# A change to a kernel

A Trainium2 kernel in Tile for eight cores. Each change is traced through the code before it is run; then its result is given, and at the end why.

## The inputs

From the reference program:

~~~python
kernel_name = 'mk_vit_tower_postln_d1_tok_img512_r4_aa7d07'
~~~

The reference program's inputs, by name, type and shape, before any split over the cores:

~~~text
x: bfloat16 [8, 32, 32, 29]
L0_tok_W: bfloat16 [29, 128]
L0_attn_Wl: bfloat16 [16, 128, 128]
L0_attn_bl: bfloat16 [16, 128]
L0_attn_Wq: bfloat16 [16, 128, 32]
L0_attn_Wk: bfloat16 [16, 128, 32]
L0_attn_Wv: bfloat16 [16, 128, 32]
L0_attn_Wo: bfloat16 [128, 512]
L0_attn_bo: bfloat16 [128]
L0_ffn_Wq: bfloat16 [128, 1024]
L0_ffn_bq: bfloat16 [1024]
L0_ffn_keys: bfloat16 [8, 2, 64, 64]
L0_ffn_w_down: bfloat16 [4096, 128]
L0_ffn_w_up: bfloat16 [4096, 128]
~~~

## The kernel

This version passes the check below.

~~~python
import heapq
import itertools
import math
import numpy as np
import concourse.bass as bass
from concourse import mybir
from concourse.masks import make_identity
from concourse.kernels.custom_comms.mesh import tile_mesh_allgather_device
PIECES = ((0, 6), (6, 7), (7, 8))
BF = mybir.dt.bfloat16
F16 = mybir.dt.float16
F32 = mybir.dt.float32
AL = mybir.AluOpType
ACTF = mybir.ActivationFunctionType
AX = mybir.AxisListType
NB = 8
SHIFT = 25.0
def input_shard_spec():
    return {"x": (("core_a", "core_b", "hbm"), None, None, None)}
def _pe_table():
    pos = np.arange(2048, dtype=np.float32)[:, None]
    div = np.exp(np.arange(0, 128, 2, dtype=np.float32) * (-math.log(10000.0) / 128))
    pe = np.zeros((2048, 128), np.float32)
    pe[:, 0::2] = np.sin(pos * div)
    pe[:, 1::2] = np.cos(pos * div)
    return np.ascontiguousarray(pe[:1024])
def kernel(tc, ins, outs):
    nc = tc.nc
    out = outs[0]
    pe_d = nc.inline_tensor(_pe_table(), name="pe_table")
    with tc.tile_pool(name="const", bufs=1) as cp, \
         tc.tile_pool(name="attn", bufs=2) as ap, \
         tc.tile_pool(name="psS", bufs=2, space=bass.MemoryType.PSUM) as psS, \
         tc.tile_pool(name="psO", bufs=1, space=bass.MemoryType.PSUM) as psO:
      fins = [cp.tile([128, 128 * (b - a) + (2 if a == 0 else 0)], BF, name=f"fin{a}") for a, b in PIECES]
      every = [cp.tile([128, 8, 128 * (b - a) + (2 if a == 0 else 0)], BF, name=f"every{a}") for a, b in PIECES]
      nc.gpsimd.memset(fins[0][:, 768:770], 0.0)
      def fin_at(blk):
          for (a, b), t in zip(PIECES, fins):
              if a <= blk < b:
                  return t[:, 128 * (blk - a):128 * (blk - a) + 128]
      def gather(i):
          a, b = PIECES[i]
          tile_mesh_allgather_device(tc, every[i][:], fins[i][:], "R p f -> S p R f", replica_groups=[list(range(8))])
      def store(i):
          a, b = PIECES[i]
          if b - a == 1:
              nc.sync.dma_start(out=out.rearrange("r (k p) d -> p r k d", p=128)[:, :, a], in_=every[i][:, :, 0:128])
          else:
              for r in range(8):
                  nc.sync.dma_start(out=out[r].rearrange("(k p) d -> p k d", p=128)[:, a:b], in_=every[i][:, r, 0:128 * (b - a)].rearrange("p (k d) -> p k d", k=b - a))
      KT = cp.tile([128, 4, 1024], F16, name="KT")
      V = cp.tile([128, NB, 16, 33], F16, name="V")
      Qbd = [cp.tile([128, 4, 4, 128], F16, name=f"Qbd{i}") for i in range(2)]
      rall = cp.tile([128, NB, 16], F32, name="rall")
      cand = [cp.tile([128, 8, 4, 8], F32, name=f"cand{i}") for i in range(2)]
      wdT = cp.tile([128, 32, 128], BF, name="wdT")
      BTbd = cp.tile([128, 4, 32, 64], BF, name="BTbd")
      PS = {}
      def mps(name):
          pool, tag = PS["pool"]
          return pool.tile([128, 512], F32, name=name, tag=tag)
      def mpq(name):
          pool, tag = PS["poolq"]
          return pool.tile([128, 512], F32, name=name, tag=tag)
      with tc.tile_pool(name="pro", bufs=1) as pro, \
           tc.tile_pool(name="psP", bufs=5, space=bass.MemoryType.PSUM) as psP:
        PS["pool"] = PS["poolq"] = (psP, "p")
        x_sb = pro.tile([128, NB, 29], BF, name="x_sb")
        nc.sync.dma_start(out=x_sb[:], in_=ins["x"].rearrange("b h w f -> (b h w) f").rearrange("(k p) f -> p k f", p=128))
        W_sb = pro.tile([29, 128], BF, name="W_sb")
        nc.scalar.dma_start(out=W_sb[:], in_=ins["L0_tok_W"][:, :])
        pe_sb = pro.tile([128, NB, 128], F32, name="pe_sb")
        pe_r = pe_d[:, :].rearrange("(k p) d -> p k d", p=128)
        nc.scalar.dma_start(out=pe_sb[:, 0:2], in_=pe_r[:, 0:2])
        Wl_sb = pro.tile([128, 16, 128], BF, name="Wl_sb")
        wqkv_sb = pro.tile([128, 16, 3, 32], BF, name="wqkv_sb")
        Wl_r = ins["L0_attn_Wl"].rearrange("h o i -> o h i")
        nc.sync.dma_start(out=Wl_sb[:, 0:8, :], in_=Wl_r[:, 0:8, :])
        for i, nm in enumerate(("Wq", "Wk", "Wv")):
            (nc.scalar, nc.sync, nc.scalar)[i].dma_start(out=wqkv_sb[:, :, i, :], in_=ins["L0_attn_" + nm].rearrange("h i d -> i h d"))
        nc.sync.dma_start(out=Wl_sb[:, 8:16, :], in_=Wl_r[:, 8:16, :])
        bl_sb = pro.tile([16, 128], BF, name="bl_sb")
        nc.sync.dma_start(out=bl_sb[:], in_=ins["L0_attn_bl"][:, :])
        nc.scalar.dma_start(out=pe_sb[:, 2:8], in_=pe_r[:, 2:8])
        Wo_sb = pro.tile([128, 512], BF, name="Wo_sb")
        nc.sync.dma_start(out=Wo_sb[:], in_=ins["L0_attn_Wo"][:, :])
        bo_sb = pro.tile([1, 128], BF, name="bo_sb")
        nc.sync.dma_start(out=bo_sb[:], in_=ins["L0_attn_bo"].rearrange("(o m) -> o m", o=1))
        Wq2_sb = pro.tile([128, 1024], BF, name="Wq2_sb")
        nc.sync.dma_start(out=Wq2_sb[:], in_=ins["L0_ffn_Wq"][:, :])
        bq_sb = pro.tile([8, 128], BF, name="bq_sb")
        nc.sync.dma_start(out=bq_sb[:], in_=ins["L0_ffn_bq"].rearrange("(h x) -> h x", h=8))
        keys_sb = pro.tile([64, 8, 2, 64], BF, name="keys_sb")
        nc.sync.dma_start(out=keys_sb[:], in_=ins["L0_ffn_keys"].rearrange("h p n c -> n h p c"))
        wd_sb = pro.tile([128, 32, 128], BF, name="wd_sb")
        wu_sb = cp.tile([128, 32, 128], BF, name="wu_sb")
        for nm, t in (("w_down", wd_sb), ("w_up", wu_sb)):
            v = ins["L0_ffn_" + nm].rearrange("(i jh j) d -> jh i j d", i=64, jh=2)
            for jh in range(2):
                nc.sync.dma_start(out=t[64 * jh:64 * jh + 64, :, :], in_=v[jh])
        idb = cp.tile([128, 128], BF, name="idb")
        make_identity(nc, idb[:])
        idh = cp.tile([128, 128], F16, name="idh")
        nc.vector.tensor_copy(out=idh[:], in_=idb[:])
        onec = cp.tile([128, 1], BF, name="onec")
        nc.vector.memset(onec[:], 1.0)
        ones = cp.tile([1, 128], F16, name="ones")
        nc.vector.memset(ones[:], 1.0)
        cmask = cp.tile([128, 4, 128], F16, name="cmask")
        nc.gpsimd.memset(cmask[:], 0.0)
        nc.gpsimd.affine_select(out=cmask[:], in_=cmask[:], pattern=[[0, 4], [1, 128]], compare_op=AL.is_ge, fill=-60000.0, base=0, channel_multiplier=-1)
        nc.scalar.preload_act_table_set("natural_log_exp_and_others")
        for q in Qbd:
            nc.gpsimd.memset(q[:].rearrange("p a b c -> p (a b c)").bitcast(F32), 0.0)
        nc.gpsimd.memset(V[:, :, :, 32:33], 1.0)
        for c in cand:
            nc.gpsimd.memset(c[:], -3.0e38)
        xT = pro.tile([29, NB, 128], BF, name="xT")
        pxt = mps("pxt")
        pxtv = pxt[:].bitcast(BF).rearrange("p (k t) -> p k t", k=NB)
        for k in range(NB):
            nc.tensor.transpose(pxtv[0:29, k, :], x_sb[:, k, :], idb[:])
        nc.vector.tensor_copy(out=xT[:], in_=pxtv[0:29])
        h0 = cp.tile([128, NB, 128], F32, name="h0")
        h0h = pro.tile([128, NB, 128], F16, name="h0h")
        h0T = cp.tile([128, NB, 128], F16, name="h0T")
        pht = mps("pht")
        phtv = pht[:].bitcast(F16).rearrange("p (k t) -> p k t", k=NB)
        def embed(a, b):
            n = b - a
            pe_ps = mps("pemb")
            pv = pe_ps[:, 0:128 * n].rearrange("p (k d) -> p k d", k=n)
            for k in range(n):
                nc.tensor.matmul(pv[:, k, :], lhsT=xT[:, a + k, :], rhs=W_sb[:], start=True, stop=True)
            nc.vector.tensor_tensor(out=h0[:, a:b, :], in0=pv, in1=pe_sb[:, a:b, :], op=AL.add)
            nc.scalar.copy(out=h0h[:, a:b, :], in_=h0[:, a:b, :])
            for k in range(a, b):
                nc.tensor.transpose(phtv[:, k, :], h0h[:, k, :], idh[:])
            nc.vector.tensor_copy(out=h0T[:, a:b], in_=phtv[:, a:b])
        embed(0, 2)
        blT = pro.tile([128, 16], BF, name="blT")
        pbl = mps("pbl")
        nc.tensor.transpose(pbl[:, 0:8].bitcast(BF), bl_sb[:], idb[0:16, 0:16])
        nc.vector.tensor_copy(out=blT[:], in_=pbl[:, 0:8].bitcast(BF))
        M_sb = cp.tile([128, 3, 16, 32], F16, name="M_sb")
        for h0_ in range(0, 16, 5):
            n = min(5, 16 - h0_)
            pf = mps("pfold")
            for k in range(n):
                h = h0_ + k
                nc.tensor.matmul(pf[:, 96 * k:96 * k + 96], lhsT=Wl_sb[:, h, :], rhs=wqkv_sb[:, h].rearrange("p a b -> p (a b)"), start=True, stop=True)
            (nc.scalar.copy if h0_ % 2 else nc.vector.tensor_copy)(out=M_sb[:, :, h0_:h0_ + n, :].rearrange("p a h d -> p h a d"),
                           in_=pf[:, 0:96 * n].rearrange("p (h a d) -> p h a d", h=n, a=3))
        bcol = cp.tile([128, 2, 4], F16, name="bcol")
        pb = mps("pbcol")
        for a, w in ((0, 0), (1, 2)):
            for h in range(16):
                r = 32 * (h % 4)
                nc.tensor.matmul(pb[r:r + 32, 4 * a + h // 4:4 * a + h // 4 + 1], lhsT=wqkv_sb[:, h, w, :], rhs=blT[:, h:h + 1], start=True, stop=True, tile_position=(0, r))
        nc.vector.tensor_copy(out=bcol[:].rearrange("p a g -> p (a g)"), in_=pb[:, 0:8])
        Mf = M_sb[:].rearrange("p a h d -> p a (h d)")
        def qkv(b):
            lx = h0T[:, b, :]
            ps = {}
            def q0():
                ps[0] = mpq("pQ")
                for g in range(4):
                    nc.tensor.matmul(ps[0][:, 128 * g:128 * g + 128], lhsT=Mf[:, 0, 128 * g:128 * g + 128], rhs=lx, start=True, stop=True)
            def q1():
                QT = ap.tile([128, 4, 128], F16, name="QT", tag="QT")
                nc.vector.tensor_tensor(out=QT[:], in0=ps[0][:].rearrange("p (g s) -> p g s", g=4), in1=bcol[:, 0, :].unsqueeze(2).broadcast_to([128, 4, 128]), op=AL.add)
                for h in range(4):
                    nc.sync.dma_start(out=Qbd[b % 2][32 * h:32 * h + 32, :, h, :], in_=QT[32 * h:32 * h + 32])
            def k0():
                ps[1] = mpq("pK")
                for g in range(4):
                    nc.tensor.matmul(ps[1][:, 128 * g:128 * g + 128], lhsT=Mf[:, 1, 128 * g:128 * g + 128], rhs=lx, start=True, stop=True)
            def k1():
                nc.scalar.copy(out=KT[:, :, 128 * b:128 * b + 128], in_=ps[1][:].rearrange("p (g s) -> p g s", g=4))
            def v0():
                ps[2] = mpq("pV")
                nc.tensor.matmul(ps[2][:], lhsT=lx, rhs=Mf[:, 2, :], start=True, stop=True)
            def v1():
                nc.scalar.copy(out=V[:, b, :, 0:32], in_=ps[2][:].rearrange("p (h d) -> p h d", h=16))
            return [q0, q1, k0, k1, v0, v1]
        for f in qkv(0):
            f()
        embed(2, 5)
        embed(5, 8)
        for f in qkv(1):
            f()
        WoT = cp.tile([128, 4, 128], BF, name="WoT")
        pwo = mps("pwo")
        pwov = pwo[:, 0:256].bitcast(BF).rearrange("p (c m) -> p c m", c=4)
        for c in range(4):
            nc.tensor.transpose(pwov[:, c, :], Wo_sb[:, 128 * c:128 * c + 128], idb[:])
        nc.vector.tensor_copy(out=WoT[:], in_=pwov)
        pbo = mps("pbo")
        for c in range(4):
            nc.tensor.matmul(pbo[0:1, 0:128], lhsT=bcol[:, 1, c:c + 1], rhs=WoT[:, c, :], start=(c == 0), stop=False)
        nc.tensor.matmul(pbo[0:1, 0:128], lhsT=ones[:, 0:1], rhs=bo_sb[:], start=False, stop=True)
        bo2 = cp.tile([1, 128], F16, name="bo2")
        nc.vector.tensor_copy(out=bo2[:], in_=pbo[0:1, 0:128])
        WqT = pro.tile([128, 8, 128], BF, name="WqT")
        pq = mps("pwq")
        pqv = pq[:].bitcast(BF).rearrange("p (h d) -> p h d", h=8)
        for h in range(8):
            nc.tensor.transpose(pqv[:, h, :], Wq2_sb[:, 128 * h:128 * h + 128], idb[:])
        nc.scalar.copy(out=WqT[:], in_=pqv)
        keysT = pro.tile([128, 8, 2, 64], BF, name="keysT")
        nc.gpsimd.memset(keysT[:], 0.0)
        pk = mps("pkeys")
        pkv = pk[:, 0:256].bitcast(BF).rearrange("p (h n) -> p h n", h=8)
        for h in range(8):
            nc.tensor.transpose(pkv[:, h, :], keys_sb[:, h].rearrange("n p c -> n (p c)"), idb[0:64, 0:64])
        for p in range(2):
            nc.vector.tensor_copy(out=keysT[64 * p:64 * p + 64, :, p, :], in_=pkv[64 * p:64 * p + 64])
        bqT = pro.tile([128, 8], BF, name="bqT")
        pbq = mps("pbq")
        nc.tensor.transpose(pbq[:, 0:4].bitcast(BF), bq_sb[:], idb[0:8, 0:8])
        nc.vector.tensor_copy(out=bqT[:], in_=pbq[:, 0:4].bitcast(BF))
        M2 = cp.tile([128, 2, 8, 64], F16, name="M2")
        B2 = cp.tile([1, 2, 8, 64], F16, name="B2")
        for g in range(2):
            pm = mps("pm2")
            pb = mps("pb2")
            for k in range(4):
                h = 4 * g + k
                rhs = keysT[:, h].rearrange("p a n -> p (a n)")
                nc.tensor.matmul(pm[:, 128 * k:128 * k + 128], lhsT=WqT[:, h, :], rhs=rhs, start=True, stop=True)
                nc.tensor.matmul(pb[0:1, 128 * k:128 * k + 128], lhsT=bqT[:, h:h + 1], rhs=rhs, start=True, stop=True)
            nc.scalar.copy(out=M2[:, :, 4 * g:4 * g + 4, :].rearrange("p a h n -> p h a n"), in_=pm[:].rearrange("p (h a n) -> p h a n", h=4, a=2))
            nc.vector.tensor_copy(out=B2[:, :, 4 * g:4 * g + 4, :].rearrange("p a h n -> p h a n"), in_=pb[0:1].rearrange("p (h a n) -> p h a n", h=4, a=2))
        M2f = M2[:].rearrange("p a h n -> p a (h n)")
        B2f = B2[:].rearrange("p a h n -> p a (h n)")
        def wd_transposes():
            for c in range(4):
                pw = mps("pwd")
                pwv = pw[:].bitcast(BF).rearrange("p (j e) -> p j e", j=8)
                for j in range(8):
                    nc.tensor.transpose(pwv[:, j, :], wd_sb[:, 8 * c + j, :], idb[:])
                nc.vector.tensor_copy(out=wdT[:, 8 * c:8 * c + 8, :], in_=pwv)
        wd_transposes()
        nc.gpsimd.memset(BTbd[:].rearrange("p a b c -> p (a b c)").bitcast(F32), 0.0)
      with tc.tile_pool(name="work", bufs=2, reuse_waits="tile") as wp, \
           tc.tile_pool(name="psU", bufs=1, space=bass.MemoryType.PSUM, reuse_waits="tile") as psU, \
           tc.tile_pool(name="psI", bufs=3, space=bass.MemoryType.PSUM, reuse_waits="tile") as psI, \
           tc.tile_pool(name="psM", bufs=1, space=bass.MemoryType.PSUM, reuse_waits="tile") as psM:
        PS["pool"] = (psM, "m")
        PS["poolq"] = (psI, "i")
        hall = cp.tile([128, NB, 128], F32, name="hall")
        FS = {}
        timeline = []
        count = itertools.count()
        def at(pos, fn):
            heapq.heappush(timeline, (pos, next(count), fn))
        def ln_stats(src):
            stt = ap.tile([128, 6], F32, name="bst", tag="bst")
            nc.vector.bn_stats(out=stt[:], in_=src[:])
            mv = ap.tile([128, 2], F32, name="mv", tag="mv")
            nc.vector.bn_aggr(out=mv[:], in_=stt[:])
            return mv
        def ln_rstd(mv):
            rs = ap.tile([128, 1], F32, name="rs", tag="rs")
            nc.scalar.activation(out=rs[:], in_=mv[:, 1:2], func=ACTF.Ln, bias=1e-5)
            nc.scalar.activation(out=rs[:], in_=rs[:], func=ACTF.Exp, scale=-0.5)
            return rs
        def ln_apply(src, mv, rs, dst):
            nc.vector.tensor_scalar(out=dst, in0=src[:], scalar1=mv[:, 0:1], scalar2=rs[:], op0=AL.subtract, op1=AL.mult)
        A0 = [0.0]
        for b in range(NB):
            A0.append(A0[-1] + max(0.5, 4 * (b + 1) / 20))
        LATE = [0.24] * (NB - 2) + [0.16, 0.08]
        D0 = [A0[b + 1] - A0[b] for b in range(NB)]
        SAFE = {}
        O = [A0[1]]
        for b in range(1, NB):
            O.append(max(A0[b + 1], O[-1] + 1))
        def attn(b, safe=False):
            L = {}
            Ps = {}
            po = {}
            pss_ = {}
            def s_exp(g, tb):
                ps = psS.tile([128, 512], F32, name="ps", tag="s")
                nc.tensor.matmul(ps[:], lhsT=KT[:, g, 128 * tb:128 * tb + 128], rhs=Qbd[b % 2][:, g].rearrange("p h s -> p (h s)"), start=True, stop=(tb != b and not safe))
                if tb == b:
                    nc.tensor.matmul(ps[:], lhsT=idh[:], rhs=cmask[:].rearrange("p h s -> p (h s)"), start=False, stop=not safe)
                if safe:
                    nc.tensor.matmul(ps[:], lhsT=SAFE["ones"][:], rhs=SAFE["md"][:, g].rearrange("p h s -> p (h s)"), start=False, stop=True)
                pss_[g, tb] = ps
            def s_e(g, tb):
                ps = pss_[g, tb]
                P = ap.tile([128, 4, 128], BF, name="P", tag="P", bufs=20)
                nc.scalar.activation(out=P[:], in_=ps[:].rearrange("p (h s) -> p h s", h=4), func=ACTF.Exp, bias=0.0 if safe else -SHIFT)
                Ps[g, tb] = P
            def pv(g, h):
                hf = g // 2
                if g == 0 and h == 0:
                    L["On"] = ap.tile([128, 16, 32], F16, name="On", tag="On")
                if g % 2 == 0 and h == 0:
                    po[hf] = psO.tile([128, 8, 33], F32, name="po", tag="o")
                hh = 4 * g + h
                for tb in range(b + 1):
                    nc.tensor.matmul(po[hf][:, hh % 8, :], lhsT=Ps[g, tb][:, h, :], rhs=V[:, tb, hh, :], start=(tb == 0), stop=(tb == b))
            def norm(hf):
                r = rall[:, b, 8 * hf:8 * hf + 8]
                nc.vector.reciprocal(out=r, in_=po[hf][:, :, 32])
                nc.vector.tensor_tensor(out=L["On"][:, 8 * hf:8 * hf + 8, :], in0=po[hf][:, :, 0:32], in1=r.unsqueeze(2).broadcast_to([128, 8, 32]), op=AL.mult)
            a, dur = A0[b], D0[b]
            n = 4 * (b + 1)
            order = list(range(b, -1, -1))
            for g in range(4):
                for k, tb in enumerate(order):
                    pos = a + dur * (g * (b + 1) + k + 0.3) / n
                    at(pos, lambda g=g, tb=tb: s_exp(g, tb))
                    at(pos + min(0.04, 1.1 * dur / n), lambda g=g, tb=tb: s_e(g, tb))
                for h in range(4):
                    at(a + dur * 0.25 * (g + 1) + 0.05 + min(0.045, 0.045 * dur) * h, lambda g=g, h=h: pv(g, h))
                if g % 2:
                    at(a + dur * 0.25 * (g + 1) + 0.05 + min(0.18, 0.18 * dur), lambda g=g: norm(g // 2))
            def t0():
                L["pt"] = mps("pOT")[:, 0:256].bitcast(F16).rearrange("p (c s) -> p c s", c=4)
                Onf = L["On"][:].rearrange("p h d -> p (h d)")
                for c in range(4):
                    nc.tensor.transpose(L["pt"][:, c, :], Onf[:, 128 * c:128 * c + 128], idh[:])
            def t1():
                L["OT"] = ap.tile([128, 4, 128], F16, name="OT", tag="OT", bufs=1)
                nc.scalar.copy(out=L["OT"][:], in_=L["pt"])
            def t2():
                py = L["py"] = mps("py")
                for c in range(4):
                    nc.tensor.matmul(py[:, 0:128], lhsT=L["OT"][:, c, :], rhs=WoT[:, c, :], start=(c == 0), stop=False)
                nc.tensor.matmul(py[:, 0:128], lhsT=ones[:], rhs=bo2[:], start=False, stop=True)
            def t3():
                hres = L["hres"] = ap.tile([128, 128], F32, name="hres", tag="hres")
                nc.vector.tensor_tensor(out=hres[:], in0=L["py"][:, 0:128], in1=h0[:, b, :], op=AL.add)
                L["mv"] = ln_stats(hres)
            def t4():
                L["rs"] = ln_rstd(L["mv"])
            def t5():
                ln_apply(L["hres"], L["mv"], L["rs"], hall[:, b, :])
            for pos, fn in ((1.27, t0), (1.33, t1), (1.38, t2), (1.44, t3), (1.50, t4), (1.56, t5)):
                at(O[b] - 1 + pos, fn)
        def f1(b):
            fs = FS[b] = {"hT": wp.tile([128, 128], F16, name="hT", tag="hT", bufs=3),
                          "AT": wp.tile([128, 32, 64], BF, name="AT", tag="AT"),
                          "BT": wp.tile([128, 32, 64], BF, name="BT", tag="BT")}
            h = hall[:, b, :]
            s = wp.tile([128, 2, 8, 64], F32, name="s", tag="sc", bufs=1)
            sf = s[:].rearrange("p a h n -> p a (h n)")
            st = wp.tile([128, 2, 8, 8], F32, name="st", tag="st", bufs=1)
            s1t, s2t = st[:, 0], st[:, 1]
            c = cand[b % 2]
            top = wp.tile([128, 8, 8], F32, name="top", tag="top", bufs=1)
            ex = wp.tile([128, 8, 8], F32, name="ex", tag="ex", bufs=1)
            Z = wp.tile([128, 8], F32, name="Z", tag="Z", bufs=1)
            off = wp.tile([128, 2, 8], F32, name="off", tag="off", bufs=1)
            ab = wp.tile([128, 2, 8], F32, name="ab", tag="ab", bufs=1)
            ta = wp.tile([128, 8], F32, name="ta", tag="ta", bufs=1)
            thr = wp.tile([128, 2, 8, 2], F32, name="thr", tag="thr", bufs=1)
            d = wp.tile([128, 2, 8, 64], F32, name="d", tag="d", bufs=1)
            e = wp.tile([128, 2, 8, 64], BF, name="e", tag="e", bufs=1)
            A = wp.tile([128, 4, 8, 64], BF, name="A", tag="A", bufs=1)
            B = wp.tile([128, 4, 8, 64], BF, name="B", tag="B")
            dA = wp.tile([128, 4, 8, 64], BF, name="dA", tag="dA", bufs=1)
            dB = wp.tile([128, 4, 8, 64], BF, name="dB", tag="dB", bufs=1)
            lt = wp.tile([128, 8, 64], BF, name="lt", tag="lt", bufs=1)
            e1, e2 = e[:, 0], e[:, 1]
            def bc_s(p):
                return s[:, p].unsqueeze(1).broadcast_to([128, 2, 8, 64])
            def bc_v(v):
                return v.rearrange("p h r -> p r h").unsqueeze(3).broadcast_to([128, 2, 8, 64])
            hh = wp.tile([128, 128], F16, name="hh", tag="hh")
            T = {}
            def c0():
                nc.vector.tensor_copy(out=hh[:], in_=h)
            def c1():
                T["pt"] = mps("phT")[:, 0:64].bitcast(F16)
                nc.tensor.transpose(T["pt"], hh[:], idh[:])
            def c2():
                nc.vector.tensor_copy(out=fs["hT"][:], in_=T["pt"])
            def sc0(p):
                T[p] = mps("pss")
                nc.tensor.matmul(T[p][:], lhsT=fs["hT"][:], rhs=M2f[:, p, :], start=True, stop=False)
                nc.tensor.matmul(T[p][:], lhsT=ones[:], rhs=B2f[:, p, :], start=False, stop=True)
            def sc1(p):
                nc.scalar.copy(out=sf[:, p, :], in_=T[p][:])
            def mx(p):
                for k in range(8):
                    nc.vector.max(out=st[:, p, k, :], in_=s[:, p, k, :])
            def eqA():
                nc.gpsimd.tensor_tensor(out=dA[:, 0:2], in0=bc_s(0), in1=bc_v(s1t[:, :, 0:2]), op=AL.subtract)
            def eqB():
                nc.gpsimd.tensor_tensor(out=dB[:, 2:4], in0=bc_s(1), in1=bc_v(s2t[:, :, 0:2]), op=AL.subtract)
            def cnd():
                nc.vector.tensor_tensor(out=c[:, :, 0, :], in0=s2t, in1=s1t[:, :, 0:1].broadcast_to([128, 8, 8]), op=AL.add)
                nc.vector.tensor_tensor(out=c[:, :, 1, 0:4], in0=s2t[:, :, 0:4], in1=s1t[:, :, 1:2].broadcast_to([128, 8, 4]), op=AL.add)
                nc.vector.tensor_tensor(out=c[:, :, 2, 0:6], in0=s1t[:, :, 2:8], in1=s2t[:, :, 0:1].broadcast_to([128, 8, 6]), op=AL.add)
                nc.vector.tensor_tensor(out=c[:, :, 3, 0:2], in0=s1t[:, :, 2:4], in1=s2t[:, :, 1:2].broadcast_to([128, 8, 2]), op=AL.add)
                for k in range(8):
                    nc.vector.max(out=top[:, k, :], in_=c[:, k].rearrange("p a b -> p (a b)"))
                nc.vector.tensor_tensor(out=ex[:], in0=top[:], in1=top[:, :, 0:1].broadcast_to([128, 8, 8]), op=AL.subtract)
            def ab1():
                nc.scalar.activation(out=ab[:], in_=st[:, :, :, 0], func=ACTF.Abs, scale=2.5e-7)
            def ab2():
                nc.scalar.activation(out=ta[:], in_=top[:, :, 7], func=ACTF.Abs, scale=2.5e-7)
                nc.scalar.activation(out=ex[:], in_=ex[:], func=ACTF.Exp)
            def ab3():
                nc.vector.tensor_tensor(out=ab[:, 0], in0=ab[:, 0], in1=ab[:, 1], op=AL.add)
            def thrs():
                nc.vector.tensor_tensor(out=ta[:], in0=top[:, :, 7], in1=ta[:], op=AL.subtract)
                nc.vector.tensor_tensor(out=ta[:], in0=ta[:], in1=ab[:, 0], op=AL.subtract)
                nc.vector.tensor_tensor(out=thr[:], in0=ta[:].unsqueeze(1).unsqueeze(3).broadcast_to([128, 2, 8, 2]), in1=st[:, :, :, 0:2], op=AL.subtract)
                nc.gpsimd.tensor_tensor(out=dA[:, 2:4], in0=bc_s(0), in1=bc_v(thr[:, 1]), op=AL.subtract)
                nc.gpsimd.tensor_tensor(out=dB[:, 0:2], in0=bc_s(1), in1=bc_v(thr[:, 0]), op=AL.subtract)
            def zsum():
                nc.vector.reduce_sum(out=Z[:], in_=ex[:], axis=AX.X)
            def zln():
                nc.scalar.activation(out=Z[:], in_=Z[:], func=ACTF.Ln)
            def offs():
                nc.vector.tensor_tensor(out=off[:, 1], in0=s2t[:, :, 0], in1=Z[:], op=AL.add)
            def expo(p):
                nc.gpsimd.tensor_tensor(out=d[:, p], in0=s[:, p], in1=(s1t[:, :, 0:1] if p == 0 else off[:, 1].unsqueeze(2)).broadcast_to([128, 8, 64]), op=AL.subtract)
            def expe(p):
                nc.scalar.activation(out=e[:, p], in_=d[:, p], func=ACTF.Exp)
            def mA0():
                nc.vector.tensor_scalar(out=lt[:], in0=dA[:, 1], scalar1=0.0, scalar2=None, op0=AL.is_lt)
                nc.vector.tensor_scalar(out=A[:, 0:2], in0=dA[:, 0:2], scalar1=0.0, scalar2=None, op0=AL.is_equal)
            def mA1():
                nc.vector.tensor_tensor(out=lt[:], in0=lt[:], in1=e1, op=AL.mult)
                nc.vector.tensor_tensor(out=A[:, 1], in0=A[:, 1], in1=e1, op=AL.mult)
            def mB0():
                nc.vector.tensor_scalar(out=dB[:, 2:4], in0=dB[:, 2:4], scalar1=0.0, scalar2=None, op0=AL.is_equal)
            def mA2():
                nc.vector.tensor_scalar(out=dA[:, 2:4], in0=dA[:, 2:4], scalar1=0.0, scalar2=None, op0=AL.is_ge)
                nc.vector.tensor_tensor(out=A[:, 2:4], in0=dA[:, 2:4], in1=lt[:].unsqueeze(1).broadcast_to([128, 2, 8, 64]), op=AL.mult)
            def mB1():
                nc.vector.tensor_scalar(out=dB[:, 0:2], in0=dB[:, 0:2], scalar1=0.0, scalar2=None, op0=AL.is_ge)
            def pB():
                (nc.gpsimd if b < NB - 2 else nc.vector).tensor_tensor(out=B[:], in0=dB[:], in1=e2.unsqueeze(1).broadcast_to([128, 4, 8, 64]), op=AL.mult)
            def tr(src, dst):
                nc.vector.transpose(
                    out=dst[:].rearrange("p t i -> p (t i)").bitcast(F32).rearrange("p (t i) -> p i t", t=32),
                    in_=src[:].rearrange("p r h i -> p (r h i)").bitcast(F32).rearrange("p (k i) -> p i k", k=32))
            late = LATE[b]
            for pos, fn in ((1.565, c0), (1.61, c1), (1.70, c2), (1.75, lambda: sc0(0)), (1.82, lambda: sc1(0)), (1.825, lambda: sc0(1)), (1.88, lambda: sc1(1)),
                            (1.89, lambda: mx(0)), (1.93, lambda: mx(1)), (1.94, eqA), (1.941, lambda: expo(0)), (2.00, eqB), (2.05, ab1),
                            (2.03, cnd), (2.10, lambda: expe(0)), (2.12, ab2), (2.13, ab3), (2.08, mA0), (2.17, zsum), (2.18, thrs), (2.20, mA1), (2.23, zln),
                            (2.24, mB0), (2.27, offs), (2.271, lambda: expo(1)), (2.35, mA2), (2.40, lambda: tr(A, fs["AT"])), (2.44, mB1), (2.48, lambda: expe(1)),
                            (2.51, pB), (2.53 + late, lambda: tr(B, fs["BT"]))):
                at(O[b] - 1 + pos, fn)
        def f2(b):
            G = wp.tile([128, 128, 32], BF, name="G", tag="G")
            fs = FS[b]
            AT, BT, hT = fs["AT"], fs["BT"], fs["hT"]
            def gate(c):
                pg = psI.tile([128, 4, 4, 32], F32, name="pg", tag="i")
                for t3 in range(4):
                    t2 = 4 * c + t3
                    for jh in range(2):
                        nc.tensor.matmul(pg[64 * jh:64 * jh + 64, t3], lhsT=AT[:, t2, :], rhs=BTbd[:, :, t2, 32 * jh:32 * jh + 32],
                                         start=True, stop=True, tile_position=(0, 64 * jh))
                pgs[c] = pg
            def gate1(c):
                pg = pgs[c]
                (nc.scalar.copy if b < NB - 2 or c % 2 else nc.vector.tensor_copy)(out=G[:].rearrange("p (q t) j -> p t q j", q=4)[:, 4 * c:4 * c + 4], in_=pg[:])
            def spread():
                for q in range(4):
                    nc.sync.dma_start(out=BTbd[32 * q:32 * q + 32, q], in_=BT[32 * q:32 * q + 32])
            po = {}
            vs = {}
            pgs = {}
            pis = {}
            def down(c4):
                pi = psI.tile([128, 4, 128], F32, name="pi", tag="i")
                for k in range(4):
                    nc.tensor.matmul(pi[:, k, :], lhsT=wdT[:, 4 * c4 + k, :], rhs=hT[:], start=True, stop=True)
                pis[c4] = pi
            def mulv(c4):
                pi = pis[c4]
                v = vs[c4] = wp.tile([128, 4, 128], BF, name="v", tag="v", bufs=3)
                nc.vector.scalar_tensor_tensor(out=v[:], in0=pi[:], scalar=0.0, in1=G[:, :, 4 * c4:4 * c4 + 4].rearrange("p t j -> p j t"), op0=AL.max, op1=AL.mult)
            def up(c4):
                if c4 == 0:
                    po[0] = psU.tile([128, 128], F32, name="pout", tag="u")[:]
                for k in range(4):
                    nc.tensor.matmul(po[0], lhsT=vs[c4][:, k, :], rhs=wu_sb[:, 4 * c4 + k, :], start=(c4 == 0 and k == 0), stop=(c4 == 7 and k == 3))
            L = {}
            def u1():
                L["o"] = wp.tile([128, 128], F32, name="o", tag="o", bufs=1)
                nc.vector.tensor_tensor(out=L["o"][:], in0=po[0], in1=hall[:, b, :], op=AL.add)
                L["mv"] = ln_stats(L["o"])
            def u2():
                L["rs"] = ln_rstd(L["mv"])
            def u3():
                ln_apply(L["o"], L["mv"], L["rs"], fin_at(b))
            o = O[b] + LATE[b]
            at(o + 1.57, spread)
            for c in range(8):
                at(o + 1.75 + 0.095 * c, lambda c=c: gate(c))
                at(o + 1.75 + 0.095 * c + 0.05, lambda c=c: gate1(c))
                at(o + 2.62 + 0.075 * c, lambda c=c: down(c))
                at(o + 2.62 + 0.075 * c + 0.05, lambda c=c: mulv(c))
                at(o + 2.62 + 0.075 * c + 0.11, lambda c=c: up(c))
            at(o + 3.34, u1)
            at(o + 3.40, u2)
            at(o + 3.47, u3)
        for b in range(NB):
            attn(b)
            at(O[b] + 0.564, lambda b=b: f1(b))
            at(O[b] + 1.56, lambda b=b: f2(b))
            if 1 <= b < NB - 1:
                for pos, f in zip((0.46, 0.52, 0.53, 0.58, 0.585, 0.635), qkv(b + 1)):
                    at(A0[b] + D0[b] * (pos - 0.3), f)
        def overflow_flag():
            rf = rall[:].rearrange("p k h -> p (k h)")
            g1 = wp.tile([128, 128], BF, name="g1", tag="g1", bufs=1)
            g2 = wp.tile([128, 128], BF, name="g2", tag="g2", bufs=1)
            nc.vector.tensor_scalar(out=g1[:], in0=rf, scalar1=1e-30, scalar2=None, op0=AL.is_ge)
            nc.vector.tensor_scalar(out=g2[:], in0=rf, scalar1=1e30, scalar2=None, op0=AL.is_le)
            nc.vector.tensor_tensor(out=g1[:], in0=g1[:], in1=g2[:], op=AL.add)
            SAFE["g"] = g1
        def overflow_flag2():
            SAFE["p"] = mpq("pflag")
            nc.tensor.matmul(SAFE["p"][0:1, 0:128], lhsT=onec[:], rhs=SAFE["g"][:], start=True, stop=True)
        def overflow_flag3():
            c1 = wp.tile([1, 1], F32, name="c1", tag="c1", bufs=1)
            nc.vector.reduce_sum(out=c1[:], in_=SAFE["p"][0:1, 0:128], axis=AX.X)
            nc.vector.tensor_scalar(out=fins[0][0:1, 768:769], in0=c1[:], scalar1=2.0 * 128 * 128 - 0.5, scalar2=None, op0=AL.is_lt)
        for n, f in enumerate((overflow_flag, overflow_flag2, overflow_flag3)):
            at(A0[NB] + 0.28 + 0.06 * n, f)
        at(O[5] + LATE[5] + 3.6, lambda: gather(0))
        with tc.manual_schedule(engines={mybir.EngineType.PE, mybir.EngineType.Activation, mybir.EngineType.DVE, mybir.EngineType.Pool}):
            while timeline:
                heapq.heappop(timeline)[2]()
        store(0)
        for i in range(1, len(PIECES)):
            gather(i)
            store(i)
        fl = ap.tile([1, 1], F32, name="fl", tag="fl", bufs=1)
        nc.vector.reduce_sum(out=fl[:], in_=every[0][0:1, :, 768], axis=AX.X)
        fli = ap.tile([1, 1], mybir.dt.int32, name="fli", tag="fli", bufs=1)
        nc.vector.tensor_copy(out=fli[:], in_=fl[:])
      unsafe = nc.values_load(fli[0:1, 0:1], min_val=0, max_val=8)
      with tc.If(unsafe > 0):
       with tc.tile_pool(name="work2", bufs=2) as wp, \
            tc.tile_pool(name="psU2", bufs=1, space=bass.MemoryType.PSUM) as psU, \
            tc.tile_pool(name="psI2", bufs=3, space=bass.MemoryType.PSUM) as psI, \
            tc.tile_pool(name="psM2", bufs=1, space=bass.MemoryType.PSUM) as psM:
        PS["pool"] = (psM, "m")
        PS["poolq"] = (psI, "i")
        SAFE["ones"] = wp.tile([128, 128], BF, name="ones128", tag="ones128", bufs=1)
        nc.vector.memset(SAFE["ones"][:], 1.0)
        def row_max(b):
            mx4 = wp.tile([128, 16, 3], F32, name="mx4", tag="mx4", bufs=1)
            nc.vector.memset(mx4[:], -3.0e38)
            for hh in range(16):
                g, h = hh // 4, hh % 4
                lq = Qbd[b % 2][:, g, h, :]
                pd = mpq("pd")
                nc.tensor.matmul(pd[:, 0:128], lhsT=lq, rhs=KT[:, g, 128 * b:128 * b + 128], start=True, stop=False)
                nc.tensor.matmul(pd[:, 0:128], lhsT=cmask[:, 0, :], rhs=idh[:], start=False, stop=True)
                nc.vector.reduce_max(out=mx4[:, hh, 0:1], in_=pd[:, 0:128], axis=AX.X)
                for c in range(0, b, 4):
                    n = min(4, b - c)
                    pd = mpq("pd")
                    nc.tensor.matmul(pd[:, 0:128 * n], lhsT=lq, rhs=KT[:, g, 128 * c:128 * (c + n)], start=True, stop=True)
                    nc.vector.reduce_max(out=mx4[:, hh, 1 + c // 4:2 + c // 4], in_=pd[:, 0:128 * n], axis=AX.X)
            m = wp.tile([128, 16], F32, name="m", tag="mrow", bufs=1)
            nc.vector.reduce_max(out=m[:], in_=mx4[:], axis=AX.X)
            mb = wp.tile([128, 16], BF, name="mb", tag="mb", bufs=1)
            nc.vector.tensor_scalar(out=mb[:], in0=m[:], scalar1=-1.0, scalar2=None, op0=AL.mult)
            md = SAFE["md"] = wp.tile([128, 4, 4, 128], BF, name="md", tag="md", bufs=1)
            nc.vector.tensor_tensor(out=md[:].rearrange("p g h s -> p (g h) s"), in0=idb[:].unsqueeze(1).broadcast_to([128, 16, 128]), in1=mb[:].unsqueeze(2).broadcast_to([128, 16, 128]), op=AL.mult)
        for b in range(NB):
            A0[b], D0[b], O[b], LATE[b] = 20.0 * b + 2, 1.0, 20.0 * b + 4, 0.24
            q0, q1 = qkv(b)[0:2]
            at(A0[b] - 2, q0)
            at(A0[b] - 1.9, q1)
            at(A0[b] - 1, lambda b=b: row_max(b))
            attn(b, safe=True)
            at(O[b] + 0.564, lambda b=b: f1(b))
            at(O[b] + 1.56, lambda b=b: f2(b))
        while timeline:
            heapq.heappop(timeline)[2]()
        for i in range(len(PIECES)):
            gather(i)
            store(i)
~~~

## The check

Each version is built for the chip and then run in the instruction-level simulator with its race detector on. The run must end, and the outputs must be finite and agree with the reference within bounds. A version can fail by a data race, a semaphore race, a deadlock, NaN or inf, wrong values, a read of memory that it has not written, or a refusal by the build. The simulator fills memory that was never written with NaN and refuses most reads of bytes that still belong to an earlier tile. Tile gives a tile its slot at its first write; tiles of one tag take their slots in the order in which the code first writes them, while other ready work may be reordered; a deadlock over slots is found when the kernel is built. The race detector takes semaphore waits and drains, with what follows from them, as order. Queue order serves between TensorE's matmuls and transposes, except in the row-tile case below; on another engine it does not order a compute instruction's write after an earlier compute instruction's read, whatever the distance. It also counts as data races, when nothing orders them, two engines on one PSUM bank and 32-partition quadrant, reads included; two matmuls from different row tiles of one tiling mode into one bank and quadrant; and two Pool instructions in which different Q7 cores both read or both write the same 16 partitions, the cores being counted from each operand's start partition. A wait on an engine's compute instruction covers its earlier compute instructions. Most reads of SBUF or PSUM bytes last written under another tensor's name are refused, padding included.

## Change 1, to the kernel above

~~~diff
--- before.py
+++ after.py
@@ -14,7 +14,7 @@
 ACTF = mybir.ActivationFunctionType
 AX = mybir.AxisListType
 NB = 8
-SHIFT = 25.0
+SHIFT = 60.0
 def input_shard_spec():
     return {"x": (("core_a", "core_b", "hbm"), None, None, None)}
 def _pe_table():
~~~

### Trace

1. The diff has one hunk. `SHIFT = 25.0` becomes `SHIFT = 60.0`. It is read once, in `s_exp`'s partner `s_e`: `func=ACTF.Exp, bias=0.0 if safe else -SHIFT`. It touches the values of the `P` tiles, and through them `po`, `rall`, `On` and the flag. No tile shape, pool tag, PSUM bank, semaphore or index is altered.

2. Scheduling. The bias stays a nonzero Python constant in the same instruction. The timeline positions come from `A0`, `D0`, `O` and `LATE`, none of which reads `SHIFT`. The main path therefore has the same instructions, slots and order. `P` keeps its 20 buffers, `ps` its two banks, `po` its one. No wait is added or lost there.

3. Does the softmax still cancel the constant? `P` is exp(s - 60). `V[:, :, :, 32:33]` is memset to 1.0, so `po[hf][:, :, 32]` is the sum of P, and columns 0 to 31 are P times V. `norm` takes the reciprocal and multiplies. The factor e^-60 stands in both and divides out, as e^-25 did.

4. Can the dtype hold the values? `P` is BF, with the exponent range of fp32; e^-60 is about 8.8e-27, and bf16 rounding is relative. The Trainium skill on PSUM says that matmul output is fp32 on trn2, so a sum near 1e-26 lies far above 1e-38. `On` is F16 but is written after the product with r in the fp32 DVE, hence holds normalised values of the size of V. An F16 `P` would have failed here; the declared dtype prevents it.

5. What of individual underflow? exp(s - 60) leaves the normal range at s below about -27. In a row whose log-sum-exp is near 0, such a key weighs e^-27, below any bound of interest. First trip, b=0: row 0 has a single unmasked key, so its sum is exactly one exponential. Masked keys have -60000 added and go to 0, as before. Last trip, b=7: up to 1024 keys per row, so the sum is dominated by the largest scores and is the least exposed.

6. The flag. `is_ge` 1e-30 and `is_le` 1e30 on r, with r = e^(60 - lse). The upper bound is ln 1e30 = 69.1, so lse below about -9.1 now trips it; before, the limit was about -44. The high limit moves from 94 to 129. Does a row with lse under -9 give a wrong output? `c1` falls short of 2*128*128 - 0.5, column 768 becomes 1, `gather(0)` carries it to all cores, and `unsafe > 0` runs the safe block on every core alike.

7. Is the safe block right when entered? Its bias is 0.0 and does not use `SHIFT`. `row_max` subtracts the row maximum through `md` and `SAFE["ones"]`, both written before `attn(b, safe=True)` reads them. KT and V are still filled; `qkv(b)[0:2]` rewrites the diagonal parts of `Qbd`. `fin_at` and `store` then overwrite the outputs. Numerically the block stands on its own.

8. Could the fast path produce inf before that? r becomes inf when the sum is below about 3e-39, that is lse under about -28. For rows 0 to a few this needs q·k near -28 on every visible key. The scores have 32 terms and no printed scale factor; the weights' magnitudes are not printed, so this cannot be formed. Sums of 32 products of order one give a spread of several units, which makes -28 a far tail. With inf, the run could already fail on the inf in `rall` before the safe block could replace the outputs. This remains possible, not shown.

9. At the top: exp(s - 60) overflows at s near 148 instead of 113, so this side gains room.

10. Weighing. Nothing structural moves; the constant divides out in `norm`, and BF with fp32 PSUM carries it. The riskiest access is `nc.vector.reciprocal(out=r, in_=po[hf][:, :, 32])` in early causal rows with strongly negative scores; the flag at 1e30 and the safe block cover rows down to about -28, and only the tail beyond is open to inf. The forecast is a pass, with a NaN or inf as the main alternative.

Verdict before the run: it passes the check (chance of passing: 75 in 100).

### Result

The version passed the check.

## Why change 1 passed

A near version produced NaN or inf:

~~~text
concourse.bass_interp.WorkerFailure: Worker process crashed during simulation: 1 (exit code 1), 2 (exit code 1), 3 (exit code 1), 4 (exit code 1), 5 (exit code 1), 6 (exit code 1), 7 (exit code 1), 8 (exit code 1)
Worker 1 raised bass_rust.NonfiniteError: rall_117 has 32768 nonfinite elements, 100%
(The other workers' errors are in this exception's `raised`, and on stderr.)
~~~

From that version to this one:

~~~diff
--- before.py
+++ after.py
@@ -15,5 +15,5 @@
 AX = mybir.AxisListType
 NB = 8
-SHIFT = 200.0
+SHIFT = 60.0
 def input_shard_spec():
     return {"x": (("core_a", "core_b", "hbm"), None, None, None)}
~~~

The place most likely to break is `nc.vector.reciprocal(out=r, in_=po[hf][:, :, 32])`. The change scales the sum read there by e^-35 against the old value.

`s_e` writes exp(s - 60) into `P`, which is BF. `V[:, :, :, 32:33]` is 1.0, so column 32 is the sum of the same exponentials that weight V, and `norm` divides the constant out. At s = 0, e^-60 is about 8.8e-27, well inside the range of BF and of fp32 PSUM. The reciprocal, about 1.1e26, lies under the 1e30 bound in `overflow_flag`. It becomes inf only if a row's log-sum-exp is below about -28; the run shows no such row. A row between about -28 and -9 only sets the flag and leads to the safe block, whose bias is 0.0.

The near version differs only in `SHIFT = 200.0`. There e^-200 is about 1e-87, below any fp32 number, so moderate scores give sums of 0 and reciprocals of inf. The message names `rall_117`, the tile that `reciprocal` writes. Its count, 32768, is not the 128 * 8 * 16 = 16384 of the printed shape; the message does not say how it counts. The deciding rule is the number range of the code's dtypes.

On a chip. No chip run of this version is shown, and a pass in the simulator leaves that open.

The trace in hindsight. The forecast was right. Steps 3, 4 and 8 decided it: the constant cancels in `norm`, the dtypes hold e^-60, and the reciprocal is the one place where the larger shift brings inf nearer; the other, exp overflowing at high scores, moves further off (step 9). The thresholds recompute: 60 - 69.1 is -9.1, 25 - 69.1 is -44.1, 60 + 69.1 is 129.1, and the reciprocal overflows near 60 - 88.7, which is -28.7.

Step 8 rested on a guess about the score spread, since the weights are not printed. The pass settles that no inf arose with these inputs. Whether the flag fired, so that the safe block recomputed the outputs, is not shown.

To carry over. When a fixed softmax shift changes, find the scores at which the sum underflows or its reciprocal overflows in the declared dtypes, and check that an overflow flag is evaluated before an inf can arise rather than after it.
